# A change to a kernel

A Trainium2 kernel in Tile for eight cores. Each change is traced through the code before it is run; then its result is given, and at the end why.

## The inputs

From the reference program:

~~~python
kernel_name = 'mk_flamingo_gated_d1_seqx_r8_78bc29'
~~~

The reference program's inputs, by name, type and shape, before any split over the cores:

~~~text
x: bfloat16 [4, 512, 128]
ctx_768: bfloat16 [4, 77, 96]
g_xattn: bfloat16 [1]
g_ffn: bfloat16 [1]
L0_xattn_Wq: bfloat16 [128, 512]
L0_xattn_Wk: bfloat16 [96, 512]
L0_xattn_Wv: bfloat16 [96, 512]
L0_xattn_Wo: bfloat16 [512, 128]
L0_xattn_bo: bfloat16 [128]
L0_ffn_Wr: bfloat16 [128, 8]
L0_ffn_W1: bfloat16 [8, 128, 512]
L0_ffn_b1: bfloat16 [8, 512]
L0_ffn_W2: bfloat16 [8, 512, 128]
L0_ffn_b2: bfloat16 [8, 128]
~~~

## The kernel

This version passes the check below.

~~~python
from concourse import bass, mybir
from concourse.replica_groups import get_cc_xor_peer_info
BF = mybir.dt.bfloat16
F32 = mybir.dt.float32
U32 = mybir.dt.uint32
AF = mybir.ActivationFunctionType
ALU = mybir.AluOpType
AX = mybir.AxisListType
EPS = 1e-5
def input_shard_spec():
    return {
        "x": (("core_a", "core_b"), "hbm", None),
        "ctx_768": (("core_a", "core_b"), None, None),
    }
def kernel(tc, ins, outs):
    nc = tc.nc
    ins = {k: v[tuple(slice(None) for _ in v.shape)] for k, v in ins.items()}
    out = outs[0][:, :, :]
    pe, dve, act, pool, sp = nc.tensor, nc.vector, nc.scalar, nc.gpsimd, nc.sync
    with (
        nc.allow_low_precision(reason="softmax max and reciprocal feed bf16 matmuls"),
        tc.sbuf_pool(name="sb", bufs=1) as sb,
        tc.psum_pool(name="ps", bufs=7) as pp,
        tc.psum_pool(name="dm", bufs=1) as dp,
        tc.manual_schedule(),
    ):
        def S(name, shape, dt=BF):
            return sb.tile(shape, dt, name=name)
        def PS(name, shape, dt=F32):
            return pp.tile(shape, dt, name=name, tag="ps")
        gath = S("gath", [64, 2, 8, 2, 128])
        mine = [S("mine0", [128, 128]), S("mine1", [128, 128])]
        ctx = S("ctx", [77, 96])
        x = S("x", [128, 2, 128])
        wq = S("wq", [128, 512])
        wk = S("wk", [96, 512])
        wv = S("wv", [96, 512])
        wox = S("wox", [128, 4, 136])
        wr = S("wr", [128, 8])
        gx = S("gx", [128, 1])
        gf = S("gf", [128, 1])
        boE = S("boE", [128, 128])
        w1 = S("w1", [128, 8, 512])
        w2 = S("w2", [128, 8, 4, 128])
        nrow = S("nrow", [8, 512])
        nrn = S("nrn", [8, 512])
        b2 = S("b2", [128, 128])
        ident = S("ident", [128, 128])
        drow = tc.dram_tile([8, 512], BF, name="drow")
        zro = S("zro", [128, 256])
        hv = S("hv", [128, 640])
        hsel = S("hsel", [128, 640])
        htv = S("htv", [128, 5, 9], F32)
        hselT = S("hselT", [128, 5, 9])
        iot = S("iot", [128, 8], F32)
        tcon = S("tcon", [128, 8, 128])
        vtbd = S("vtbd", [128, 1128])
        ktbd = S("ktbd", [128, 4, 154])
        asb = S("asb", [128, 640])
        mt = S("mt", [128, 2, 128])
        rz = S("rz", [128, 2, 128])
        oh = S("oh", [128, 2, 128])
        e0 = S("e0", [128, 128])
        cen = S("cen", [128, 128])
        iw = S("iw", [128, 136])
        cwl = S("cwl", [128, 8])
        mhalf = S("mhalf", [128, 2], F32)
        tgx = S("tgx", [128, 1], F32)
        tgf = S("tgf", [128, 1], F32)
        junk = S("junk", [128, 2], F32)
        wT = dp.tile([128, 512], F32, name="wT")
        def flip(in_, slot):
            o = wT[:, 256 + slot * 128:384 + slot * 128]
            pe.matmul(o, lhsT=in_, rhs=ident[:], start=True, stop=True)
            return o
        def dm(n):
            for _ in range(n):
                pe.matmul(wT[:, 0:256], lhsT=zro[:, 0:128], rhs=zro[:], start=True, stop=True)
        sp.dma_start(out=ctx[:], in_=ins["ctx_768"][0])
        act.dma_start(out=wk[:], in_=ins["L0_xattn_Wk"])
        xv = ins["x"].rearrange("b (t p) d -> p (b t) d", t=2)
        sp.dma_start(out=x[:, 0, :], in_=xv[:, 0, :])
        act.dma_start(out=wq[:], in_=ins["L0_xattn_Wq"])
        sp.dma_start(out=x[:, 1, :], in_=xv[:, 1, :])
        sp.dma_start(out=wv[:], in_=ins["L0_xattn_Wv"])
        sp.dma_start(out=nrow[:], in_=ins["L0_ffn_W1"][:, 127, :])
        sp.dma_start(out=wox[:, :, 0:128], in_=ins["L0_xattn_Wo"].rearrange("(j p) n -> p j n", p=128))
        sp.dma_start(out=gx[:], in_=ins["g_xattn"].partition_broadcast(128))
        sp.dma_start(out=wr[:], in_=ins["L0_ffn_Wr"])
        pool.memset(ident[:], 1.0)
        pool.affine_select(out=ident[:], in_=ident[:], pattern=[[-1, 128]], compare_op=ALU.is_equal, fill=0.0, base=0, channel_multiplier=1)
        pool.iota(hv[:], [[1, 640]], base=-38, channel_multiplier=-77, allow_small_or_imprecise_dtypes=True)
        pool.iota(htv[:], [[128, 5], [-77, 9]], base=-38, channel_multiplier=1, allow_small_or_imprecise_dtypes=True)
        pool.memset(mhalf[:], -0.5)
        pool.iota(iot[:], [[1, 8]], base=0, channel_multiplier=0, allow_small_or_imprecise_dtypes=True)
        dve.memset(zro[:], 0.0)
        act.activation(out=junk[:, 0:1], in_=zro[:, 0:1], func=AF.Tanh)
        dve.memset(ktbd[:], 0.0)
        dve.memset(boE[:], 0.0)
        dve.memset(b2[:], 0.0)
        dve.memset(vtbd[:], 0.0)
        dve.tensor_tensor(out=hv[:], in0=hv[:], in1=hv[:], op=ALU.mult)
        dve.tensor_scalar(out=hsel[:], in0=hv[:], scalar1=1480.0, scalar2=None, op0=ALU.is_le)
        sp.dma_start(out=boE[:, 0:1], in_=ins["L0_xattn_bo"].unsqueeze(1))
        sp.dma_start(out=gf[:], in_=ins["g_ffn"].partition_broadcast(128))
        st = S("st", [128, 2, 9], F32)
        mv = S("mv", [128, 2, 2], F32)
        rs = S("rs", [128, 2], F32)
        xn = S("xn", [128, 2, 128])
        st2 = S("st2", [128, 2, 9], F32)
        for q in (st, st2):
            pool.memset(q[:, :, 6:8], 0.0)
            pool.memset(q[:, :, 8:9], 128 * EPS)
        xT = S("xT", [128, 2, 128])
        rzE = S("rzE", [128, 640])
        xnT = S("xnT", [128, 2, 128])
        ctxT = S("ctxT", [96, 77])
        wqT = S("wqT", [128, 4, 128])
        woT = S("woT", [128, 4, 128])
        bsb = S("bsb", [128, 5, 136])
        box = S("box", [128, 136])
        dm(9)
        pct = PS("pct", [96, 77], BF)
        pe.transpose(pct[:], ctx[:], ident[0:77, 0:77])
        dve.tensor_copy(out=ctxT[:], in_=pct[:])
        dve.tensor_tensor(out=htv[:], in0=htv[:], in1=htv[:], op=ALU.mult)
        dm(2)
        pk = PS("pk", [128, 4, 77])
        for j in range(4):
            pe.matmul(pk[:, j, :], lhsT=wk[:, j * 128:(j + 1) * 128], rhs=ctxT[:], start=True, stop=True)
        act.copy(out=ktbd[64:128, :, 77:154], in_=pk[64:128])
        act.copy(out=ktbd[0:64, :, 0:77], in_=pk[0:64])
        dm(2)
        pwqs = []
        for h in range(2):
            pwq = PS(f"pwq{h}", [128, 2, 128], BF)
            for j in range(2):
                pe.transpose(pwq[:, j, :], wq[:, (2 * h + j) * 128:(2 * h + j + 1) * 128], ident[:])
            pwqs.append(pwq)
        act.copy(out=wqT[:, 2:4, :], in_=pwqs[1][:])
        dve.bn_stats(out=st[:, 0, 0:6], in_=x[:, 0, :])
        dve.tensor_scalar(out=hselT[:], in0=htv[:], scalar1=1480.0, scalar2=None, op0=ALU.is_le)
        dve.bn_aggr(out=mv[:, 0, :], in_=st[:, 0, :])
        pool.tensor_tensor(out=rs[:, 0:1], in0=mv[:, 0, 1:2], in1=mhalf[:, 0:1], op=ALU.pow)
        dve.tensor_scalar(out=cen[:], in0=ident[:], scalar1=-1.0 / 128, scalar2=None, op0=ALU.add)
        dve.memset(rz[:], 0.0)
        dve.memset(rzE[:, 616:640], 0.0)
        dve.bn_stats(out=st[:, 1, 0:6], in_=x[:, 1, :])
        dve.tensor_copy(out=wqT[:, 0:2, :], in_=pwqs[0][:])
        dve.tensor_scalar(out=xn[:, 0, :], in0=x[:, 0, :], scalar1=mv[:, 0, 0:1], scalar2=rs[:, 0:1], op0=ALU.subtract, op1=ALU.mult)
        dve.bn_aggr(out=mv[:, 1, :], in_=st[:, 1, :])
        pool.tensor_tensor(out=rs[:, 1:2], in0=mv[:, 1, 1:2], in1=mhalf[:, 0:1], op=ALU.pow)
        pool.tensor_scalar(out=xn[:, 1, :], in0=x[:, 1, :], scalar1=mv[:, 1, 0:1], scalar2=rs[:, 1:2], op0=ALU.subtract, op1=ALU.mult)
        pas = [PS("pa0", [128, 308]), PS("pa1", [128, 308])]
        def amat(half):
            for jj in range(2):
                j = half * 2 + jj
                pe.matmul(pas[half][:, jj * 154:(jj + 1) * 154], lhsT=wqT[:, j, :], rhs=ktbd[:, j, :], start=True, stop=True)
            act.copy(out=asb[:, half * 308:half * 308 + 308], in_=pas[half][:])
        amat(0)
        pxn = [PS("pxn0", [128, 128], BF), None]
        pe.transpose(pxn[0][:], xn[:, 0, :], ident[:])
        amat(1)
        dve.memset(mt[:], 0.0)
        dve.tensor_scalar(out=nrn[:], in0=nrow[:], scalar1=-1.0, scalar2=None, op0=ALU.mult)
        w1v = ins["L0_ffn_W1"].rearrange("e d f -> d e f")
        for g in range(2):
            sp.dma_start(out=w1[:, 4 * g:4 * g + 4, :], in_=w1v[:, 4 * g:4 * g + 4, :])
            if g == 0:
                sp.dma_start(out=drow[:], in_=nrn[:])
        sp.dma_start(out=b2[0:8, :], in_=ins["L0_ffn_b2"])
        for g in range(2):
            sp.dma_start(out=w1[127:128, 4 * g:4 * g + 4, :], in_=ins["L0_ffn_b1"][4 * g:4 * g + 4].unsqueeze(0))
        dve.tensor_copy(out=xnT[:, 0, :], in_=pxn[0][:])
        dve.memset(asb[:, 616:640], 0.0)
        dve.tensor_copy(out=iw[:, 0:128], in_=ident[:])
        dve.memset(oh[:], 0.0)
        dve.memset(e0[:], 0.0)
        grp = [(0, 2), (2, 5)]
        PT = [S("PT0", [128, 5, 128]), S("PT1", [128, 5, 128])]
        Pn = [S("Pn0", [128, 5, 128]), S("Pn1", [128, 5, 128])]
        mtT = [S("mtT0", [128, 128]), S("mtT1", [128, 128])]
        rzT = [S("rzT0", [128, 128]), S("rzT1", [128, 128])]
        po = [None, None]
        pS = [[None, None], [None, None]]
        pmt = [None, None]
        pT = [[None, None], [None, None]]
        pU = [[None, None], [None, None]]
        def score(t, h):
            p = pS[t][h] = PS(f"pS{t}{h}", [128, 308])
            pe.matmul(p[:], lhsT=xnT[:, t, :], rhs=asb[:, h * 308:(h + 1) * 308], start=True, stop=True)
        def smax(t, h):
            dve.tensor_reduce(out=mt[:, t, h * 4:(h + 1) * 4], in_=pS[t][h][:].rearrange("p (a l) -> p a l", l=77), axis=AX.X, op=ALU.max)
        def maxT(t):
            pmt[t] = PS(f"pmt{t}", [128, 128], BF)
            pe.transpose(pmt[t][:], mt[:, t, :], ident[:])
        def maxTs(t):
            dve.tensor_scalar(out=mtT[t][:], in0=pmt[t][:], scalar1=-1.0, scalar2=None, op0=ALU.mult)
        def scoreA(t, g):
            c0, c1 = grp[g]
            p = pT[t][g] = PS(f"pT{t}{g}", [128, 3, 128])
            for c in range(c0, c1):
                pe.matmul(p[:, c - c0, :], lhsT=asb[:, c * 128:(c + 1) * 128], rhs=xnT[:, t, :], start=c == c0, stop=False, skip_group_check=True)
        def scoreT(t, g):
            c0, c1 = grp[g]
            for c in range(c0, c1):
                pe.matmul(pT[t][g][:, c - c0, :], lhsT=hsel[:, c * 128:(c + 1) * 128], rhs=mtT[t][:], start=False, stop=True, skip_group_check=True)
        def sexp(t, g):
            c0, c1 = grp[g]
            act.activation(out=PT[t][:, c0:c1, :], in_=pT[t][g][:, 0:c1 - c0, :], func=AF.Exp, scale=0.125)
        pbs = {}
        def bmat(cs):
            pb = pbs[cs] = PS(f"pb{cs[0]}", [128, 3, 136])
            for i, c in enumerate(cs):
                js = [j for j in range(4) if j * 154 < (c + 1) * 128 and (j + 1) * 154 > c * 128]
                for j in js:
                    o = j * 256 + (c - j * 154 // 128) * 128
                    pe.matmul(pb[:, i, :], lhsT=vtbd[:, o:o + 128], rhs=wox[:, j, :], start=j == js[0], stop=j == js[-1])
        def bev(cs):
            n = len(cs)
            act.activation(out=bsb[:, cs[0]:cs[0] + n, :], in_=pbs[cs][:, 0:n, :], func=AF.Copy, scale=tgx[:])
        def sums(t):
            pZ = PS(f"pZ{t}", [128, 9])
            for c in range(5):
                pe.matmul(pZ[:], lhsT=PT[t][:, c, :], rhs=hselT[:, c, :], start=c == 0, stop=c == 4)
            dve.reciprocal(out=rz[:, t, 0:9], in_=pZ[:])
        def sumsT(t):
            if t == 0:
                dve.tensor_copy(out=rzE[:, 0:616].rearrange("p (h l) -> p h l", l=77), in_=rz[:, 0, 0:8].unsqueeze(2).broadcast_to([128, 8, 77]))
                return
            pzt = PS(f"pzt{t}", [128, 128], BF)
            pe.transpose(pzt[:], rz[:, t, :], ident[:])
            act.copy(out=rzT[t][:], in_=pzt[:])
        def outx(t):
            p = po[t] = PS(f"po{t}", [128, 512])
            pe.matmul(p[:, 0:136], lhsT=xT[:, t, :], rhs=iw[:], start=True, stop=False)
            pe.matmul(p[:, 128:136], lhsT=xT[:, t, :], rhs=cwl[:], start=False, stop=False)
        def bcast(t, g):
            c0, c1 = grp[g]
            p = pU[t][g] = PS(f"pU{t}{g}", [128, 3, 128])
            for c in range(c0, c1):
                if t == 0:
                    pe.matmul(p[:, c - c0, :], lhsT=rzE[:, c * 128:(c + 1) * 128], rhs=ident[:], start=True, stop=True)
                else:
                    pe.matmul(p[:, c - c0, :], lhsT=hsel[:, c * 128:(c + 1) * 128], rhs=rzT[t][:], start=True, stop=True)
        def norm(t, g):
            c0, c1 = grp[g]
            dve.tensor_tensor(
                out=Pn[t][:, c0:c1, :].rearrange("p c (s q) -> p c q s", s=2),
                in0=PT[t][:, c0:c1, :].rearrange("p c (q s) -> p c q s", s=2),
                in1=pU[t][g][:, 0:c1 - c0, :].rearrange("p c (q s) -> p c q s", s=2),
                op=ALU.mult,
            )
        def outp(t, g):
            c0, c1 = grp[g]
            for c in range(c0, c1):
                pe.matmul(po[t][:, 0:136], lhsT=Pn[t][:, c, :], rhs=bsb[:, c, :], start=False, stop=False)
            if g:
                pe.matmul(po[t][:, 0:136], lhsT=e0[:], rhs=box[:], start=False, stop=True)
        score(0, 0)
        smax(0, 0)
        pv = PS("pv", [128, 4, 77])
        for j in range(4):
            pe.matmul(pv[:, j, :], lhsT=wv[:, j * 128:(j + 1) * 128], rhs=ctxT[:], start=True, stop=True)
        score(0, 1)
        smax(0, 1)
        vview = vtbd[:].rearrange("p (j q) -> p j q", q=282)
        act.copy(out=vview[64:128, :, 77:154], in_=pv[64:128])
        act.copy(out=vview[0:64, :, 0:77], in_=pv[0:64])
        pcw = wT[:, 256:264]
        pe.matmul(pcw, lhsT=cen[:], rhs=wr[:], start=True, stop=True)
        act.copy(out=iw[:, 128:136], in_=pcw)
        pwo = PS("pwo", [128, 4, 128], BF)
        for j in range(4):
            pe.transpose(pwo[:, j, :], wox[:, j, 0:128], ident[:])
        act.copy(out=woT[:], in_=pwo[:])
        px = PS("px", [128, 2, 128], BF)
        for t in range(2):
            pe.transpose(px[:, t, :], x[:, t, :], ident[:])
        scoreA(0, 0)
        scoreA(0, 1)
        maxT(0)
        pxn[1] = PS("pxn1", [128, 128], BF)
        pe.transpose(pxn[1][:], xn[:, 1, :], ident[:])
        act.copy(out=xnT[:, 1, :], in_=pxn[1][:])
        for t in range(2):
            dve.tensor_copy(out=xT[:, t, :].rearrange("p (s q) -> p q s", s=2), in_=px[:, t, :].rearrange("p (q s) -> p q s", s=2))
            if t == 0:
                maxTs(0)
        act.activation(out=tgx[:], in_=gx[:], func=AF.Tanh)
        scoreT(0, 0)
        sexp(0, 0)
        scoreT(0, 1)
        sexp(0, 1)
        score(1, 0)
        smax(1, 0)
        score(1, 1)
        smax(1, 1)
        pww = wT[:, 264:296].rearrange("p (j k) -> p j k", k=8)
        for j in range(4):
            pe.matmul(pww[:, j, :], lhsT=woT[:, j, :], rhs=iw[:, 128:136], start=True, stop=True)
        act.copy(out=wox[:, :, 128:136], in_=pww)
        pbo = PS("pbo", [128, 136])
        pe.matmul(pbo[:], lhsT=boE[:], rhs=iw[:], start=True, stop=True)
        act.activation(out=box[:], in_=pbo[:], func=AF.Copy, scale=tgx[:])
        scoreA(1, 0)
        sums(0)
        scoreA(1, 1)
        sumsT(0)
        maxT(1)
        maxTs(1)
        bmat((0, 1, 2))
        bev((0, 1, 2))
        bmat((3, 4))
        bev((3, 4))
        bcast(0, 0)
        bcast(0, 1)
        dve.tensor_tensor(out=cwl[:], in0=pcw, in1=iw[:, 128:136], op=ALU.subtract)
        dve.memset(e0[0:1, :], 1.0)
        scoreT(1, 0)
        sexp(1, 0)
        scoreT(1, 1)
        sexp(1, 1)
        outx(0)
        norm(0, 0)
        norm(0, 1)
        outp(0, 0)
        outp(0, 1)
        act.activation(out=tgf[:], in_=gf[:], func=AF.Tanh)
        act.dma_start(out=w2[:], in_=ins["L0_ffn_W2"].rearrange("e (p c) d -> p e c d", c=4))
        pool.iota(tcon[:], [[1, 8], [0, 128]], base=0, channel_multiplier=0, allow_small_or_imprecise_dtypes=True)
        pool.affine_select(out=tcon[:], in_=tcon[:], pattern=[[0, 8], [-1, 128]], compare_op=ALU.is_equal, fill=-1.0, base=0, channel_multiplier=1)
        for g in range(2):
            src = drow[4 * g:4 * g + 4, :].rearrange("e f -> (e f)")
            pool.dma_start(out=w1[0:127, 4 * g:4 * g + 4, :], in_=src.partition_broadcast(127), accum_op=ALU.add)
        class T:
            pass
        R = [T(), T()]
        for t, r in enumerate(R):
            r.st = st2[:, t, :]
            r.mv = S(f"mv2{t}", [128, 2], F32)
            r.rs = S(f"rs2{t}", [128, 1], F32)
            r.mx = S(f"mx{t}", [128, 8], F32)
            r.ix = S(f"ix{t}", [128, 8], U32)
            r.ixf = S(f"ixf{t}", [128, 1], F32)
            r.D = S(f"D{t}", [128, 8, 128])
            r.xn2 = S(f"xn2{t}", [128, 128])
            r.ohT = S(f"ohT{t}", [128, 128])
            r.xe = S(f"xeT{t}", [128, 8, 128])
            r.nb = S(f"nb{t}", [128, 1], F32)
            r.pex = S(f"pex{t}", [128, 8], F32)
            r.sm = S(f"sm{t}", [128, 1], F32)
            r.w = S(f"wgt{t}", [128, 1], F32)
            r.o8 = S(f"o8{t}", [128, 4], F32)
            r.o4 = S(f"o4{t}", [128, 4], F32)
            r.acc = S(f"acc{t}", [128, 128], F32)
            r.g = [S(f"g{t}0", [128, 4, 128]), S(f"g{t}1", [128, 4, 128])]
        def route_a(t):
            r, p = R[t], po[t]
            lg = p[:, 128:136]
            dve.bn_stats(out=r.st[:, 0:6], in_=p[:, 0:128])
            dve.max(out=r.mx[:], in_=lg)
            if t == 0:
                sums(1)
            dve.bn_aggr(out=r.mv[:], in_=r.st)
            pool.tensor_tensor(out=r.rs[:], in0=r.mv[:, 1:2], in1=mhalf[:, 0:1], op=ALU.pow)
            dve.max_index(out=r.ix[:], in_max=r.mx[:], in_values=lg)
            dve.tensor_copy(out=r.ixf[:], in_=r.ix[:, 0:1])
        def spots(t, e0_, e1_):
            r = R[t]
            dve.tensor_scalar(out=r.D[:, e0_:e1_, :], in0=tcon[:, e0_:e1_, :], scalar1=r.ixf[:], scalar2=None, op0=ALU.is_equal)
        def normed(t):
            r, p = R[t], po[t]
            dve.tensor_scalar(out=r.xn2[:, 0:127], in0=p[:, 0:127], scalar1=r.mv[:, 0:1], scalar2=r.rs[:], op0=ALU.subtract, op1=ALU.mult)
        def onehot(t):
            dve.tensor_scalar(out=oh[:, t, 0:8], in0=iot[:], scalar1=R[t].ixf[:], scalar2=None, op0=ALU.is_equal)
        def spread(t, k):
            r = R[t]
            e0_, e1_ = ((0, 2), (2, 4), (4, 8))[k]
            pX = PS(f"pX{t}{k}", [128, e1_ - e0_, 128])
            pe.matmul(pX[:], lhsT=r.xn2[:], rhs=r.D[:, e0_:e1_, :], start=True, stop=True)
            (dve.tensor_copy if t else act.copy)(out=r.xe[:, e0_:e1_, :], in_=pX[:])
        def onehotT(t):
            r = R[t]
            r.poh = flip(oh[:, t, :], t)
            (dve.tensor_copy if t else act.copy)(out=r.ohT[:], in_=r.poh)
        def weight(t):
            r = R[t]
            dve.reciprocal(out=r.w[:], in_=r.sm[:])
            pool.tensor_tensor(out=r.o8[:], in0=oh[:, t, 0:4], in1=oh[:, t, 4:8], op=ALU.add)
            pool.tensor_tensor(out=r.w[:], in0=r.w[:], in1=tgf[:], op=ALU.mult)
            pool.tensor_scalar(out=r.o4[:], in0=r.o8[:], scalar1=r.w[:], scalar2=None, op0=ALU.mult)
        def up(t, g, f0=0, f1=4):
            r = R[t]
            if f0 == 0:
                r.pH = PS(f"pH{t}{g}", [128, 4, 128])
            for fc in range(f0, f1):
                for e in range(4 * g, 4 * g + 4):
                    pe.matmul(r.pH[:, fc, :], lhsT=w1[:, e, fc::4], rhs=r.xe[:, e, :], start=e == 4 * g, stop=e == 4 * g + 3)
            return r.pH
        def gelu(t, g, pH):
            for h in range(2):
                act.activation(out=R[t].g[g][:, 2 * h:2 * h + 2, :], in_=pH[:, 2 * h:2 * h + 2, :], func=AF.Gelu)
        def bias2(t):
            r = R[t]
            pe.matmul(po[t][:, 256:384], lhsT=r.ohT[:], rhs=b2[:], start=True, stop=True)
            dve.scalar_tensor_tensor(out=r.acc[:], in0=po[t][:, 256:384], scalar=r.w[:], in1=r.acc[:], op0=ALU.mult, op1=ALU.add)
        def pexp(t):
            r = R[t]
            dve.tensor_scalar(out=r.nb[:], in0=r.mx[:, 0:1], scalar1=r.rs[:], scalar2=-1.0, op0=ALU.mult, op1=ALU.mult)
            act.activation(out=r.pex[:], in_=po[t][:, 128:136], func=AF.Exp, scale=r.rs[:], bias=r.nb[:], accum_out=r.sm[:])
        def down(t):
            r = R[t]
            for i in range(4):
                pY = PS(f"pY{t}{i}", [128, 128])
                for k in range(8):
                    g, fc = k // 4, k % 4
                    pe.matmul(pY[:], lhsT=r.g[g][:, fc, :], rhs=w2[:, 4 * g + i, fc, :], start=k == 0, stop=k == 7)
                dve.scalar_tensor_tensor(out=mine[t][:] if i == 3 else r.acc[:], in0=pY[:], scalar=r.o4[:, i:i + 1], in1=r.acc[:], op0=ALU.mult, op1=ALU.add)
        for r in R:
            dve.memset(r.xn2[:, 127:128], 1.0)
        route_a(0)
        pool.memset(gath[:, 1], 0.0)
        dm(4)
        sumsT(1)
        outx(1)
        bcast(1, 0)
        bcast(1, 1)
        spots(0, 0, 4)
        normed(0)
        spread(0, 0)
        spread(0, 1)
        norm(1, 0)
        norm(1, 1)
        spots(0, 4, 8)
        outp(1, 0)
        h00 = up(0, 0, 0, 1)
        outp(1, 1)
        pexp(0)
        onehot(0)
        spread(0, 2)
        up(0, 0, 1, 4)
        act.copy(out=R[0].acc[:], in_=po[0][:, 0:128])
        route_a(1)
        onehotT(0)
        spots(1, 0, 4)
        normed(1)
        spots(1, 4, 8)
        h01 = up(0, 1, 0, 3)
        pexp(1)
        for k in range(3):
            spread(1, k)
            if k == 1:
                weight(0)
        up(0, 1, 3, 4)
        act.activation(out=junk[:, 1:2], in_=R[1].sm[:], func=AF.Gelu)
        onehot(1)
        gelu(0, 0, h00)
        gelu(0, 1, h01)
        h10 = up(1, 0)
        onehotT(1)
        weight(1)
        bias2(0)
        dve.tensor_copy(out=R[1].acc[:], in_=po[1][:, 0:128])
        gelu(1, 0, h10)
        h11 = up(1, 1)
        bias2(1)
        gelu(1, 1, h11)
        down(0)
        down(1)
        o = out.rearrange("b (h t q s) d -> q t (b h) s d", t=2, q=64, s=2)
        first_a = act.partition_id() == 0
        first_s = sp.partition_id() == 0
        with tc.collective(replica_groups=[list(range(8))], shared_outs=[gath[:]], sems=2) as cc:
            for t in range(2):
                recv = cc.sems[t]
                for arm in tc.SwitchCoreId([mybir.EngineType.Pool], n=128):
                    r = arm.logical % 8
                    if r:
                        p = get_cc_xor_peer_info(arm.logical, r, node_id_4=arm.node_id_4)
                        for k in range(2):
                            cc.remote_dma(gath[:, t, r, k], mine[t][64 * k:64 * k + 64, :], remote_sem=recv, pid=p.peer_pid, routing_id=p.peer_routing_id, dma_engine_mask=p.peer_dma_mask)
                    else:
                        if t == 0:
                            cc.wait_entry_barrier(synchronizes=[gath[:]])
                        n = 0
                        for q in range(1, 8):
                            n += get_cc_xor_peer_info(arm.logical + q, q, node_id_4=arm.node_id_4).peer_dma_mask.bit_count()
                        cc.wait_inc(recv, 2 * n, acquire=[gath[:, t]])
                only = {} if t else {"cond": first_a}
                for k in range(2):
                    act.dma_start(out=o[:, t, 0, k, :], in_=mine[t][64 * k:64 * k + 64, :], **only)
                only = {} if t else {"cond": first_s}
                sp.dma_start(out=o[:, t, 1:8], in_=gath[:, t, 1:8], **only)
~~~

## The check

Each version is built for the chip and then run in the instruction-level simulator with its race detector on. The run must end, and the outputs must be finite and agree with the reference within bounds. A version can fail by a data race, a semaphore race, a deadlock, NaN or inf, wrong values, a read of memory that it has not written, or a refusal by the build. The simulator fills memory that was never written with NaN and refuses most reads of bytes that still belong to an earlier tile. Tile gives a tile its slot at its first write; tiles of one tag take their slots in the order in which the code first writes them, while other ready work may be reordered; a deadlock over slots is found when the kernel is built.

## Change 1, to the kernel above

~~~diff
--- before.py
+++ after.py
@@ -226,37 +226,34 @@
             dve.reciprocal(out=rz[:, t, 0:9], in_=pZ[:])
         def sumsT(t):
             if t == 0:
-                dve.tensor_copy(out=rzE[:, 0:616].rearrange("p (h l) -> p h l", l=77), in_=rz[:, 0, 0:8].unsqueeze(2).broadcast_to([128, 8, 77]))
+                for h in (0, 4):
+                    dve.tensor_copy(out=rzE[:, h * 77:h * 77 + 308].rearrange("p (h l) -> p h l", l=77), in_=rz[:, 0, h:h + 4].unsqueeze(2).broadcast_to([128, 4, 77]))
                 return
             pzt = PS(f"pzt{t}", [128, 128], BF)
             pe.transpose(pzt[:], rz[:, t, :], ident[:])
             act.copy(out=rzT[t][:], in_=pzt[:])
+        def rows(a):
+            return a.rearrange("p (q s) -> p s q", s=2)
         def outx(t):
             p = po[t] = PS(f"po{t}", [128, 512])
-            pe.matmul(p[:, 0:136], lhsT=xT[:, t, :], rhs=iw[:], start=True, stop=False)
-            pe.matmul(p[:, 128:136], lhsT=xT[:, t, :], rhs=cwl[:], start=False, stop=False)
+            pe.matmul(p[:, 0:136], lhsT=rows(xT[:, t, :]), rhs=iw[:], start=True, stop=False)
+            pe.matmul(p[:, 128:136], lhsT=rows(xT[:, t, :]), rhs=cwl[:], start=False, stop=False)
+            pe.matmul(p[:, 0:136], lhsT=e0[:], rhs=box[:], start=False, stop=False)
         def bcast(t, g):
             c0, c1 = grp[g]
-            p = pU[t][g] = PS(f"pU{t}{g}", [128, 3, 128])
+            p = pU[t][g] = PS(f"pU{t}{g}", [128, 3, 128], F32 if t else BF)
             for c in range(c0, c1):
                 if t == 0:
-                    pe.matmul(p[:, c - c0, :], lhsT=rzE[:, c * 128:(c + 1) * 128], rhs=ident[:], start=True, stop=True)
+                    pe.transpose(p[:, c - c0, :], rzE[:, c * 128:(c + 1) * 128], ident[:])
                 else:
                     pe.matmul(p[:, c - c0, :], lhsT=hsel[:, c * 128:(c + 1) * 128], rhs=rzT[t][:], start=True, stop=True)
         def norm(t, g):
             c0, c1 = grp[g]
-            dve.tensor_tensor(
-                out=Pn[t][:, c0:c1, :].rearrange("p c (s q) -> p c q s", s=2),
-                in0=PT[t][:, c0:c1, :].rearrange("p c (q s) -> p c q s", s=2),
-                in1=pU[t][g][:, 0:c1 - c0, :].rearrange("p c (q s) -> p c q s", s=2),
-                op=ALU.mult,
-            )
+            dve.tensor_tensor(out=Pn[t][:, c0:c1, :], in0=PT[t][:, c0:c1, :], in1=pU[t][g][:, 0:c1 - c0, :], op=ALU.mult)
         def outp(t, g):
             c0, c1 = grp[g]
             for c in range(c0, c1):
-                pe.matmul(po[t][:, 0:136], lhsT=Pn[t][:, c, :], rhs=bsb[:, c, :], start=False, stop=False)
-            if g:
-                pe.matmul(po[t][:, 0:136], lhsT=e0[:], rhs=box[:], start=False, stop=True)
+                pe.matmul(po[t][:, 0:136], lhsT=rows(Pn[t][:, c, :]), rhs=bsb[:, c, :], start=False, stop=c == 4)
         score(0, 0)
         smax(0, 0)
         pv = PS("pv", [128, 4, 77])
@@ -284,9 +281,11 @@
         pe.transpose(pxn[1][:], xn[:, 1, :], ident[:])
         act.copy(out=xnT[:, 1, :], in_=pxn[1][:])
         for t in range(2):
-            dve.tensor_copy(out=xT[:, t, :].rearrange("p (s q) -> p q s", s=2), in_=px[:, t, :].rearrange("p (q s) -> p q s", s=2))
+            dve.tensor_copy(out=xT[:, t, :], in_=px[:, t, :])
             if t == 0:
                 maxTs(0)
+        dve.tensor_tensor(out=cwl[:], in0=pcw, in1=iw[:, 128:136], op=ALU.subtract)
+        dve.memset(e0[0:1, :], 1.0)
         act.activation(out=tgx[:], in_=gx[:], func=AF.Tanh)
         scoreT(0, 0)
         sexp(0, 0)
@@ -307,16 +306,14 @@
         sums(0)
         scoreA(1, 1)
         sumsT(0)
-        maxT(1)
-        maxTs(1)
         bmat((0, 1, 2))
         bev((0, 1, 2))
         bmat((3, 4))
         bev((3, 4))
+        maxT(1)
         bcast(0, 0)
         bcast(0, 1)
-        dve.tensor_tensor(out=cwl[:], in0=pcw, in1=iw[:, 128:136], op=ALU.subtract)
-        dve.memset(e0[0:1, :], 1.0)
+        maxTs(1)
         scoreT(1, 0)
         sexp(1, 0)
         scoreT(1, 1)
~~~

### Trace

1. The hunks, in order.
 - `sumsT(0)`: one broadcast copy into `rzE[:, 0:616]` becomes two of 308 columns.
 - `rows` is new: a stride-2 view used as `lhsT`.
 - `outx`: reads `xT` through `rows`, and takes the `e0`/`box` matmul.
 - `bcast`: for t=0, `pU` is BF and is filled by `pe.transpose`.
 - `norm`: plain order, no permutation.
 - `outp`: `lhsT` goes through `rows`, the `e0` matmul goes, and stop is at `c == 4`.
 - `xT` copy: plain order. The `cwl` and `e0[0:1]` writes move up beside it.
 - `maxT(1)` moves after the `bmat`/`bev` calls, and `maxTs(1)` moves after `bcast(0, 1)`. Pool tag "ps" is affected.

2. `sumsT(0)`. For h=0 the destination is columns 0:308 and the source is heads 0:4. For h=4 the destination is 308:616 and the source is heads 4:8. Each is 4×77=308. The union is 0:616, as before, and 616:640 comes from `dve.memset(rzE[:, 616:640], 0.0)`. All 640 columns read by `bcast` are written.

3. Does `rows` give the same row order as the removed permutation? Old: `xT` viewed `(s q) -> q s` was filled from `px` viewed `(q s) -> q s`, so column s·64+q held x row 2q+s. New: column 2q+s holds row 2q+s, and the view `p s q` lists index s·64+q as column 2q+s. First trips: index 0 is column 0 and index 1 is column 2; index 64 is column 1; index 127 is column 127. Output partition s·64+q receives row 2q+s in both. `Pn` gets the same treatment: the old `norm` wrote position s·64+q from 2q+s, and the new one writes plainly and permutes on load. Both terms of `po` use one order, and `mine[t][64 * k:64 * k + 64, :]` with the output view `(q s)` still matches.

4. Is the view legal as a stationary operand? It is [128, 2, 64] with steps 1 and 2 in the free dimension; dim 0 is still the partition with one-row steps, as the Trainium skill's SBUF page requires. It holds 128 columns, giving 128 output partitions. Later dims are step/count pairs along the partition, so the two-level pattern is encodable. Strided weights also appear in `w1[:, e, fc::4]`, and 3-D operands appear as rhs in `r.D[:, e0_:e1_, :]`. The one difference is a 3-D `lhsT` with a 2-D output; no printed line shows the builder's shape check, so a small residue remains.

5. `bcast(0, g)`. The old product was rzEᵀ·I in fp32; the new one is the transpose of the same bf16 block, the same numbers. The output dtype BF equals the input dtype, which the PSUM page demands of transposes on trn2. Each slice is 128 elements of 2 bytes, unit step, starting at bytes 0, 256 and 512: every pair is an aligned word. Each transpose clears the bank's bits, but not data, so earlier slices survive and nothing accumulates there. For g=0 two of the three slices are written, and `norm` reads `0:c1 - c0` = two. `pT` with g=0 has the same extent.

6. `norm(0, g)` has in0 in SBUF bf16 and in1 in PSUM bf16: one PSUM input, and reads may be any dtype. The output is SBUF. Legal. For t=1, in1 is F32 PSUM as before. `PT` is fully written by `sexp`.

7. `outx`/`outp` accumulation. The order is: 0:136 with start=True, 128:136 added, then `e0`·`box` on 0:136 added, then c=0,1 for g=0 and c=2,3,4 for g=1 with stop at c=4. All five chunks are added once and the bias once. The `e0` term is the same for all output rows, so it needs no `rows`. Does another start=True hit that bank in between? `bias2` uses `po[t][:, 256:384]` with start=True, but only after the `po` logits and residual are finished, so lost bits no longer matter.

8. Who writes `box` and `e0` before the moved matmul? `box` is written by `act.activation(out=box[:], in_=pbo[:]...)`, which precedes `scoreA(1, 0)` in the code, ahead of `outx(0)`. `e0` is zeroed by `dve.memset(e0[:], 0.0)` far above, then row 0 is set to 1.0 after the `xT` copies. Both are tracked tiles, so the PE read is ordered behind both.

9. `cwl` moved up. It reads `pcw` (`wT[:, 256:264]`) and `iw[:, 128:136]`. Both come earlier: the `pe.matmul(pcw, ...)` and `act.copy(out=iw[:, 128:136], in_=pcw)` lines. Could a bank conflict appear on `wT`? The ACT read of `pcw` is ordered before, because `cwl` needs the `iw` it writes. The `pww` matmuls into 264:296 of the same bank are traced after `cwl`; Tile serializes same-bank pairs of two engines within one tensor, so they wait for the DVE read. The ACT copy of `pww` depends on those matmuls and so follows too.

10. Can that new wait cycle? `pww` waits on DVE's `cwl`; DVE before it needs `px` and `pmt0`, all PE work placed earlier, and ACT's `iw` copy, placed before `woT`. No later instruction is needed. Closed.

11. Slots, seven in "ps". New order of first writes from the `scoreA(1, 0)` call: pT10, pZ0, pT11, pb0, pb3, pmt1, pU00, pU01, po0. Suspicion: does `pU01` need `pT10` back, which only `sexp(1, 0)` releases, after `scoreT(1, 0)` queued behind `bcast(0, 1)` on PE? Under strict rotation yes, but the old order pT10, pZ0, pT11, pmt1, pb0, pb3, pU00, pU01 has `pU01` in the same eighth place, so strict rotation would have cycled in the version stated to pass. Slots come from a free pool.

12. Count held tiles at `pU01`. pT10 and pT11 are held until `sexp(1, *)`, pmt1 until `maxTs(1)`, and pU00 until `norm(0, 0)`. pZ0 is freed by the reciprocal, and pb0 and pb3 by `bev`, whose inputs `vtbd`, `wox`, `tgx` are earlier. Four held plus the new one is five of seven. At `po0`, pmt1, pT10 and pT11 all have readers queued ahead of `outx(0)`, leaving pU00 and pU01. No cycle.

13. `maxT(1)`/`maxTs(1)`. PE transposes `mt[:, 1]` after `smax(1, *)`; DVE then reads pmt1 after the `rzE` copies, whose source is `sums(0)`, already passed on PE. `scoreT(1, 0)` reads `mtT[1]` afterwards. On DVE nothing between needs later PE work: `norm(0, 0)` follows `maxTs(1)`, and `bcast` waits only for `rzE`. Closed.

14. Weighing. Values, row order, accumulation flags, written bytes and slots all close. The riskiest new access is the 3-D stationary view `rows(...)`; partition steps in dim 0 alone and a 128-column total close it, apart from the builder's unseen check on its shape. The forecast is a pass.

Verdict before the run: it passes the check (chance of passing: 88 in 100).

### Result

The version was refused by the build.

~~~text
AssertionError: matmul: the stationary operand (lhsT) lowers to [[256, 128], [1, 2], [2, 64]], which must be a [K, M] pattern with exactly one free dimension (got 3 dims including the partition dim); slice or rearrange lhsT so its free dims merge (the compiler back end: "RHS AP can only have one free dimension")
~~~

## Trying a fix

The message says that `lhsT` lowers to `[[256, 128], [1, 2], [2, 64]]`: partition step 256 with 128 partitions, then two free dimensions. That is `rows(xT[:, t, :])`, since `xT` has 2*128 elements per partition. The trace's step 4 left this shape check open. Steps 1 and 2 cannot merge into one, and `rows(Pn[t][:, c, :])` in `outp` repeats the slip. The new `rows` line is the fault. A repair can supply plain 128-column operands while `po` still holds row 2q+s at partition s*64+q. Restoring the permuted `xT` copy and `norm` would undo much of the change. Every on-chip step treats the rows of `x` independently, so loading row 2q+s into partition s*64+q carries the order through `xn`, `xT`, the scores, `rz` and `PT` to `po`. The plain copies then stay.

~~~diff
--- before.py
+++ after.py
@@ -79,8 +79,10 @@
         sp.dma_start(out=ctx[:], in_=ins["ctx_768"][0])
         act.dma_start(out=wk[:], in_=ins["L0_xattn_Wk"])
-        xv = ins["x"].rearrange("b (t p) d -> p (b t) d", t=2)
-        sp.dma_start(out=x[:, 0, :], in_=xv[:, 0, :])
+        xv = ins["x"].rearrange("b (t q s) d -> s q (b t) d", t=2, s=2)
+        for s in range(2):
+            sp.dma_start(out=x[64 * s:64 * s + 64, 0, :], in_=xv[s, :, 0, :])
         act.dma_start(out=wq[:], in_=ins["L0_xattn_Wq"])
-        sp.dma_start(out=x[:, 1, :], in_=xv[:, 1, :])
+        for s in range(2):
+            sp.dma_start(out=x[64 * s:64 * s + 64, 1, :], in_=xv[s, :, 1, :])
         sp.dma_start(out=wv[:], in_=ins["L0_xattn_Wv"])
         sp.dma_start(out=nrow[:], in_=ins["L0_ffn_W1"][:, 127, :])
@@ -233,10 +235,8 @@
             pe.transpose(pzt[:], rz[:, t, :], ident[:])
             act.copy(out=rzT[t][:], in_=pzt[:])
-        def rows(a):
-            return a.rearrange("p (q s) -> p s q", s=2)
         def outx(t):
             p = po[t] = PS(f"po{t}", [128, 512])
-            pe.matmul(p[:, 0:136], lhsT=rows(xT[:, t, :]), rhs=iw[:], start=True, stop=False)
-            pe.matmul(p[:, 128:136], lhsT=rows(xT[:, t, :]), rhs=cwl[:], start=False, stop=False)
+            pe.matmul(p[:, 0:136], lhsT=xT[:, t, :], rhs=iw[:], start=True, stop=False)
+            pe.matmul(p[:, 128:136], lhsT=xT[:, t, :], rhs=cwl[:], start=False, stop=False)
             pe.matmul(p[:, 0:136], lhsT=e0[:], rhs=box[:], start=False, stop=False)
         def bcast(t, g):
@@ -254,5 +254,5 @@
             c0, c1 = grp[g]
             for c in range(c0, c1):
-                pe.matmul(po[t][:, 0:136], lhsT=rows(Pn[t][:, c, :]), rhs=bsb[:, c, :], start=False, stop=c == 4)
+                pe.matmul(po[t][:, 0:136], lhsT=Pn[t][:, c, :], rhs=bsb[:, c, :], start=False, stop=c == 4)
         score(0, 0)
         smax(0, 0)
~~~

Both stationary operands become one unit-step run of 128 columns. The four loads fill 2*64 partitions for each tile, so all of `x` is written, and the output view already undoes this row order. Two extra DMAs and a split DRAM view are the new risk. The refusal may also have hidden a fault in the BF `pU` tiles or in the moved `maxT(1)`, but steps 5 and 12 argue against both. A pass is expected. Chance of passing: 88 in 100.

The patched version passed the check.

The run confirms that the check accepts the plain `lhsT` operands, the `x` rows reordered at the load, and the rest of the change with them. It tested no hunk alone, and the patched version was not run on a chip. The patch cures the fault and keeps all the plain copies; in exchange, two `x` loads become four of 64 partitions each. The writes of `xT` and both halves of `xnT` could carry the same order instead.

## Why change 1 failed

The rule that decides comes from the build's message: a stationary operand is a [K, M] pattern with exactly one free dimension. Two free dimensions become one only if the outer step equals the inner step times the inner count, here 2×64 = 128, and in `rows` it is 1. Before the change, the `xT` copy and `norm` put the rows in order as they wrote, so the matmuls in `outx` and `outp` loaded contiguous columns.

On a chip. The build refuses this version, so no program exists and nothing reaches a chip.

The trace in hindsight. Step 4 went wrong. It states "the two-level pattern is encodable" and takes a general operand rule on partitions and step/count pairs as permission for the stationary operand, for which the build asks more.

Its precedents do not match. `w1[:, e, fc::4]` is strided but has one free dimension, step 4 and count 128; `r.D[:, e0_:e1_, :]` is `rhs`, the moving operand. Listing the printed `lhsT` operands would have shown that none outside the change carries two unmergeable free dimensions. Step 4 named the unseen shape check, but with the wrong worry, a 3-D `lhsT` against a 2-D output, and step 14 discounted it.

Step 11 leans on the passing version, but step 12 counts the held tiles separately. The order that step 3 derives, row 2q+s at partition s·64+q, is what the patched version keeps. The `bcast` transposes, the moved lines and the accumulation order also stay in it.

To carry over. When a change moves a permutation from a copy into a matmul's `lhsT` view, write out its step/count pairs and check that the free dimensions merge into one. A strided `lhsT` with one free dimension, or a multi-dimensional `rhs`, is no precedent for an `lhsT` with two free dimensions that do not merge.
